# A change to a kernel

A Trainium2 kernel in raw Bass. Each change is traced through the code before it is run; then its result is given, and at the end why.

## The inputs

From the reference program:

~~~python
kernel_name = 'mk_gnn_preln_d1_gnn_r32_bf7e59'
~~~

The reference program's inputs, by name, type and shape:

~~~text
x: float32 [3125, 128]
src: int32 [103125]
dst: int32 [103125]
L0_gnn_Wq: float32 [2, 128, 128]
L0_gnn_bq: float32 [2, 128]
L0_gnn_Wk: float32 [2, 128, 128]
L0_gnn_bk: float32 [2, 128]
L0_gnn_Wv: float32 [2, 128, 128]
L0_gnn_bv: float32 [2, 128]
L0_gnn_Wo: float32 [2, 128, 128]
L0_gnn_bo: float32 [2, 128]
L0_gnn_Wpos: float32 [2, 128, 128]
L0_gnn_bpos: float32 [2, 128]
L0_gnn_Wdeg: float32 [2, 1, 128]
L0_gnn_bdeg: float32 [2, 128]
L0_gnn_ln1_g: float32 [2, 128]
L0_gnn_ln1_b: float32 [2, 128]
L0_gnn_ln2_g: float32 [2, 128]
L0_gnn_ln2_b: float32 [2, 128]
L0_gnn_W1: float32 [2, 128, 512]
L0_gnn_b1: float32 [2, 512]
L0_gnn_W2: float32 [2, 512, 128]
L0_gnn_b2: float32 [2, 128]
~~~

## The kernel

This version passes the check below. Parts that the changes do not touch are left out, as marked.

~~~python
from contextlib import ExitStack
import numpy as np
import concourse.bass as bass
from concourse import mybir
F32 = mybir.dt.float32
BF16 = mybir.dt.bfloat16
I32 = mybir.dt.int32
U32 = mybir.dt.uint32
U8 = mybir.dt.uint8
ALU = mybir.AluOpType
ACT = mybir.ActivationFunctionType
AX = mybir.AxisListType.X
ENG = mybir.EngineType
P = 128
N, D, H, L, FF = 3125, 128, 8, 2, 512
HD = D // H
E = 103125
BLOCKS = -(-N // P)
NP = BLOCKS * P
TAIL = N - (BLOCKS - 1) * P
TILES = -(-E // P)
G = 4
RING = 8
OH = 4
STEPS = TILES - 1 + BLOCKS
GROUPS = -(-STEPS // G)
STEPS_P = GROUPS * G
TILES_P = STEPS_P - (BLOCKS - 1)
SC = -(-STEPS_P // P)
TC = -(-TILES_P // P)
BODY = 4
BODIES = GROUPS // BODY
FC = FF // P
STEP_CONSTS = 8
CONSTS = 22
KV = 2 * D
AGG = D + H
LO = 64
HI = NP // LO
RANKED = BLOCKS - 1
CHUNK_SIZES = (3, 3, 3, 3, 3, 3, 3, 2, 2)
CHUNKS = [(sum(CHUNK_SIZES[:c]), size) for c, size in enumerate(CHUNK_SIZES)]
NCH = len(CHUNKS)
CB = max(CHUNK_SIZES)
def ready(c):
    last = CHUNKS[c][0] + CHUNKS[c][1]
    return GROUPS if last == BLOCKS else -(-(last * (STEPS_P - 2) // RANKED) // G)
READY = [ready(c) for c in range(NCH)]
BASE = [r + 1 for r in READY]
HT = 52
HSTEPS = -(-TILES // HT)
HE = HSTEPS * HT
W_POS, W_QKV, W_O, W_1, W_2 = 0, D, 4 * D, 5 * D, 5 * D + FF
W_COLS = W_2 + FC * D
V_G1, V_B1, V_G2, V_B2, V_POS, V_DEG, V_FF = range(W_COLS, W_COLS + 7)
W_ALL = V_FF + FC
R_QKV, R_O, R_2 = 0, 3 * D, 4 * D
R_ALL = 5 * D
DVE_NORM, DVE_O, DVE_LN2, DVE_Y, DVE_LN1, DVE_POS, DVE_QKV, DVE_SCORES, DVE_Q2, DVE_LOOP, DVE_Q3 = 0, 2, 4, 9, 11, 13, 14, 16, 17, 18, 19
PE_OUT, PE_O, PE_LN2, PE_FF, PE_Y, PE_LN1, PE_POS, PE_QKV = 1, 2, 5, 6, 8, 12, 13, 14
ACT_OUT, ACT_STD2, ACT_LN2, ACT_FF, ACT_STD1, ACT_LN1, ACT_Q1, ACT_LOOP, ACT_Q2 = 1, 3, 5, 6, 10, 12, 16, 17, 18
SP_OUT, SP_TABLE = 10, 16
SLOTS = BASE[-1] + DVE_Q3 + 1
def step_of(n):
    return n // GROUPS, n % GROUPS
def gathers(n):
    return min(G, STEPS - n % GROUPS * G)
def landed(n):
    return 16 * sum(gathers(k) for k in range(n % RING, n + 1, RING))
def blocks_by(c):
    return CHUNKS[c][0] + CHUNKS[c][1]
def turn_numbers():
    turns, used = {}, [0] * 8
    def use(phase, c, what, k):
        turns[phase, c, what] = (k, used[k])
        used[k] += 1
    for c in range(NCH):
        use(0, c, "ln1", 1 + 2 * (c % 2))
        use(0, c, "pos", 4 + c % 2)
        for j in range(CHUNKS[c][1]):
            use(0, c, f"p{j}", 6 + (CHUNKS[c][0] + j) % 2)
    for phase in range(1, L + 1):
        for s in range(SLOTS):
            for c in range(NCH):
                a, b = (4, 6) if c == NCH - 1 else (3, 1) if c == NCH - 2 else (1, 3)
                at = s - BASE[c]
                if at == PE_OUT:
                    use(phase, c, "out", a)
                elif at == PE_O:
                    use(phase, c, "o", b)
                elif at == PE_LN2:
# ... lines 92 to 97 left out
                if phase < L:
# ... lines 99 to 102 left out
                    elif at == PE_QKV:
                        use(phase, c, "p0", a)
                        use(phase, c, "p1", b)
                    elif at == PE_QKV + 1 and CHUNKS[c][1] == 3:
                        use(phase, c, "p2", a)
    return turns
TURN = turn_numbers()
def build(nc, x_in, src_flat, src_tiles, dst_tiles, dst_last, weights, rows, wdeg_in, out):
    with ExitStack() as ctx:
        def sb(name, shape, dt=F32):
            return ctx.enter_context(nc.sbuf_tensor(name, shape, dt))
        def sem(name):
            return ctx.enter_context(nc.semaphore(name))
        bank = [ctx.enter_context(nc.psum_tensor(f"bank{i}", [P, 512], F32)) for i in range(8)]
        kv_table = [nc.dram_tensor(f"kv_table{l}", [NP, KV], F32, kind="Internal").ap() for l in range(L)]
        rel_table = nc.dram_tensor("rel_table", [SC * P, P], BF16, kind="Internal").ap()
# ... lines 119 to 125 left out
        w = [sb(f"w{l}", [P, W_ALL]) for l in range(L)]
        row = [sb(f"row{l}", [P, R_ALL]) for l in range(L)]
        wdeg = sb("wdeg", [1, L, D])
        pos_bias = sb("pos_bias", [P, L])
        x0 = sb("x0", [P, BLOCKS, D])
        x = sb("x", [P, BLOCKS, D])
        xn = sb("xn", [P, 2, CB, D])
        xnT = sb("xnT", [P, 2, CB * P])
        qkv = sb("qkv", [P, 2, CB, 3 * D])
        hT = sb("hT", [P, FC, CB * P])
        qp = sb("qp", [P, BLOCKS, 3, D], BF16)
        qres = sb("qres", [P, 2, CB, D])
        agg = sb("agg", [P, BLOCKS, AGG])
        stats = sb("stats", [P, BLOCKS, 6])
        mv = sb("mv", [P, BLOCKS, 2])
        std = sb("std", [P, BLOCKS])
        rstd = sb("rstd", [P, BLOCKS])
        shift = sb("shift", [P, BLOCKS])
        x_sums = sb("x_sums", [P, 2, BLOCKS])
        loop_prod = sb("loop_prod", [P, CB, D])
        loop_att = sb("loop_att", [P, BLOCKS * H])
        loop_nan = sb("loop_nan", [P, BLOCKS * H], U8)
        rsum = sb("rsum", [P, BLOCKS, H])
        degrow = sb("degrow", [1, NP])
        rel = sb("rel", [P, SC * P])
        srcidx = sb("srcidx", [P, SC * P], U32)
        rankrow = sb("rankrow", [1, SC * P], I32)
        relT = sb("relT", [P, 2, BODY, G * P], BF16)
        apart = sb("apart", [P, G * P], BF16)
        kvr = sb("kvr", [P, RING, G, KV])
        onehot = sb("onehot", [P, OH, G, P])
        onehotT = sb("onehotT", [P, 2, G, P], BF16)
        prod = sb("prod", [P, G, D])
        att = sb("att", [P, 2, G * H])
        attc = sb("attc", [P, 2, G * H])
        attnan = sb("attnan", [P, 2, G * H], U8)
        msg = sb("msg", [P, 2, G, AGG])
        last_i = sb("last_i", [P, TC], I32)
        last_f = sb("last_f", [P, TC])
        thr = sb("thr", [P, BLOCKS - 1])
        below = sb("below", [P, BLOCKS - 1, TC])
        count = sb("count", [P, BLOCKS - 1])
        first = sb("first", [P, BLOCKS + 1])
        number = sb("number", [P, BLOCKS])
        number128 = sb("number128", [P, BLOCKS])
        pinned = sb("pinned", [P, BLOCKS])
        size = sb("size", [P, BLOCKS])
        key = sb("key", [P, BLOCKS])
        smaller = sb("smaller", [P, BLOCKS, BLOCKS])
        sized = sb("sized", [P, BLOCKS, BLOCKS])
        rank = sb("rank", [P, BLOCKS])
        begin = sb("begin", [P, BLOCKS])
        end = sb("end", [P, BLOCKS])
        ahead = sb("ahead", [P, BLOCKS])
        perm = sb("perm", [P, BLOCKS])
        permrow = sb("permrow", [1, BLOCKS], I32)
        stepno = sb("stepno", [P, SC])
        ended = sb("ended", [P, SC, BLOCKS])
        inside = sb("inside", [P, SC, BLOCKS])
        steprank = sb("steprank", [P, SC])
        block128 = sb("block128", [P, SC])
        tile_f = sb("tile_f", [P, SC])
        tileno = sb("tileno", [P, SC], U32)
        rankT = sb("rankT", [SC, P], I32)
        half_of = sb("half_of", [HI, BLOCKS])
        halfno = sb("halfno", [HI, 1])
# ... lines 192 to 199 left out
        degR = sb("degR", [HI, LO])
        src_nat = qkv[:].rearrange("p u b c -> p (u b c)")[:, 0:HE].bitcast(I32)
        spare = agg[:].rearrange("p b c -> p (b c)")
        low_i = spare[:, 0:HE].bitcast(I32)
        high_i = spare[:, HE:2 * HE].bitcast(I32)
        squares = agg[:, :, 0:D]
        spare = qp[:].rearrange("p b k c -> p (b k c)")
        low = spare[:, 0:HE]
        high = spare[:, HE:2 * HE]
        oh_low = spare[:, 2 * HE:2 * HE + 2 * LO * HT].rearrange("p (u n t) -> p u n t", u=2, t=HT)
        spare = kvr[:].rearrange("p r g c -> p (r g c)")
        step_dst, step_src = (spare[:, k * SC * P:(k + 1) * SC * P].bitcast(I32) for k in range(2))
        step_dst_f, step_src_f = (spare[:, k * SC * P:(k + 1) * SC * P] for k in (2, 3))
        xn_all = spare[:, 0:NP].rearrange("p (b c) -> p b c", c=D)
        spare_bf = spare[:, 4 * SC * P:].bitcast(BF16)
        digit = spare_bf[:, 0:LO * HT].rearrange("p (n t) -> p n t", t=HT)
        oh_high = spare_bf[:, LO * HT:(LO + 2 * HI) * HT].rearrange("p (u n t) -> p u n t", u=2, t=HT)
        rel_bf = prod[:].rearrange("p j d -> p (j d)")[:, 0:SC * P // 2].bitcast(BF16)
        s_x = sem("s_x")
        s_last = sem("s_last")
# ... lines 220 to 232 left out
        s_halfperm = sem("s_halfperm")
        s_rows = sem("s_rows")
        s_rows_f = sem("s_rows_f")
        s_rowsT_ps = sem("s_rowsT_ps")
# ... lines 237 to 262 left out
        s_xn_all = sem("s_xn_all")
# ... lines 264 to 268 left out
        s_rsum = sem("s_rsum")
        s_norm = sem("s_norm")
        s_var2 = sem("s_var2")
        s_std2 = sem("s_std2")
        s_rstd2 = sem("s_rstd2")
        s_xn2 = sem("s_xn2")
        s_var1 = sem("s_var1")
        s_std1 = sem("s_std1")
        s_rstd1 = sem("s_rstd1")
        s_xn1 = sem("s_xn1")
        s_q1 = sem("s_q1")
        s_r1 = sem("s_r1")
        s_q2 = sem("s_q2")
        s_q3 = sem("s_q3")
        s_table = [sem(f"s_table{u}") for u in range(2)]
        s_loop_att = sem("s_loop_att")
        s_loop_ex = sem("s_loop_ex")
        s_agg0 = sem("s_agg0")
        s_out = sem("s_out")
        s_rel_bf = sem("s_rel_bf")
        s_rel_table = sem("s_rel_table")
        s_relT = [sem(f"s_relT{u}") for u in range(2)]
        s_apart = sem("s_apart")
        s_kv = [sem(f"s_kv{r}") for r in range(RING)]
        s_oh = sem("s_oh")
        s_ohT = sem("s_ohT")
        s_qe = sem("s_qe")
        s_prod = sem("s_prod")
        s_att = sem("s_att")
        s_clip = sem("s_clip")
        s_attc = sem("s_attc")
        s_ex = sem("s_ex")
        s_den = sem("s_den")
        s_msg = sem("s_msg")
        s_agg_ps = sem("s_agg_ps")
        s_agg = sem("s_agg")
        def blocks_of(t, c):
            b0, nb = CHUNKS[c]
            return t[:, b0:b0 + nb, :]
        def bank_blocks(phase, c, what):
            return bank[TURN[phase, c, what][0]][:, 0:CHUNKS[c][1] * D].rearrange("p (b c) -> p b c", c=D)
        def bank_cols(phase, c, what):
            return bank[TURN[phase, c, what][0]][:, 0:CHUNKS[c][1] * P]
        def full(phase, c, what):
            k, before = TURN[phase, c, what]
            return s_full[k], before + 1
        def read(phase, c, what):
            k, before = TURN[phase, c, what]
            return s_read[k], before + 1
        def buffer(phase, c):
            return (phase * NCH + c) % 2
        def stored(m):
            return 16 * sum(CHUNKS[k % NCH][1] for k in range(m % 2, m + 1, 2))
        def last_p(c):
            return f"p{CHUNKS[c][1] - 1}"
        def agg_bank(n, j):
            return bank[4 + 2 * (n % 2) + j // 2][:, j % 2 * AGG:(j % 2 + 1) * AGG]
        ex = bank[0][:, G * H:2 * G * H]
        iota_ps = bank[0][:, P:2 * P]
        b2_ps = bank[0][:, 2 * P:3 * P]
        bo_ps = bank[0][:, 3 * P:4 * P]
        def read_ranks(engine, n):
            g = n % GROUPS
            return nc.values_load_multi_w_load_instructions(rankrow[0:1, g * G:(g + 1) * G], engines=(engine,), min_val=0, max_val=BLOCKS - 1,
                                                            skip_runtime_bounds_check_because="a count of the blocks whose steps have ended")[1]
        def read_perm(engine, b0, nb, top=BLOCKS - 1):
            return nc.values_load_multi_w_load_instructions(permrow[0:1, b0:b0 + nb], engines=(engine,), min_val=0, max_val=top,
                                                            skip_runtime_bounds_check_because="the number of the block that has a rank")[1]
        program = ctx.enter_context(nc.Block())
        @program.sync
        def _(sp):
            sp.dma_start(last_i[:], dst_last).then_inc(s_last, 16)
            sp.dma_start(src_nat, src_flat).then_inc(s_src, 16)
            for l in range(L):
                sp.dma_start(w[l][:], weights[l]).then_inc(s_w, 16)
                sp.dma_start(row[l][:], rows[l:l + 1, :].broadcast_to([P, R_ALL])).then_inc(s_w, 16)
            sp.dma_start(wdeg[:], wdeg_in).then_inc(s_w, 16)
            sp.wait_ge(s_perm, 1)
            by_block = x_in.rearrange("(b p) c -> p b c", p=P)
            for b0, nb in CHUNKS:
                for j, b in enumerate(read_perm(ENG.SP, b0, nb)):
                    sp.dma_start(x0[:, b0 + j:b0 + j + 1, :], by_block[:, bass.ds(b, 1), :]).then_inc(s_x, 16)
            sp.wait_ge(s_rankT, 1)
            sp.dma_start(rankrow[0:1, :].rearrange("a (c i) -> a c i", i=P), rankT[:].rearrange("c (a i) -> c a i", a=1)).then_inc(s_rankrow, 16)
            sp.wait_ge(s_rel_bf, 1)
            sp.dma_start(rel_table.rearrange("(c p) e -> p c e", p=P), rel_bf.rearrange("p (c e) -> p c e", e=P)).then_inc(s_rel_table, 16)
            sp.wait_ge(s_rel_table, 16)
            def rel_rows(body):
                if body >= 2:
                    sp.wait_ge(s_ohT, (body - 1) * BODY)
                steps = body % BODIES * BODY * G
                sp.dma_start(relT[:, body % 2, :, :].rearrange("p r c -> p (r c)"),
                             rel_table[steps:steps + BODY * G, :].rearrange("(a s) e -> a (s e)", a=1).broadcast_to([P, BODY * G * P])).then_inc(s_relT[body % 2], 16)
            rel_rows(0)
            rel_rows(1)
            sp.wait_ge(s_degR, 1)
            sp.dma_start(degrow[0:1, :].rearrange("a (c i) -> a c i", i=LO), degR[:].rearrange("c (a i) -> c a i", a=1)).then_inc(s_degrow, 16)
            def store_table(l, c):
                b0, nb = CHUNKS[c]
                blocks = read_perm(ENG.SP, b0, nb)
                sp.wait_ge(*read(l, c, last_p(c)))
                table = kv_table[l].rearrange("(b p) c -> p b c", p=P)
                for j, b in enumerate(blocks):
                    sp.dma_start(table[:, bass.ds(b, 1), :], qkv[:, buffer(l, c), j:j + 1, D:3 * D]).then_inc(s_table[buffer(l, c)], 16)
            def store_out(c):
                b0, nb = CHUNKS[c]
                ranks = read_perm(ENG.SP, b0, min(nb, RANKED - b0), RANKED - 1)
                sp.wait_ge(*read(L, c, "y"))
                by_block = out[0:RANKED * P, :].rearrange("(b p) c -> p b c", p=P)
                for j, b in enumerate(ranks):
                    sp.dma_start(by_block[:, bass.ds(b, 1), :], x[:, b0 + j:b0 + j + 1, :]).then_inc(s_out, 16)
                if blocks_by(c) == BLOCKS:
                    sp.dma_start(out[RANKED * P:N, :], x[0:TAIL, RANKED, :]).then_inc(s_out, 16)
            for c in range(NCH):
                store_table(0, c)
            for l in range(L):
                for s in range(SLOTS):
                    if s < GROUPS and s % BODY == 2 and l * BODIES + s // BODY + 2 < L * BODIES:
                        rel_rows(l * BODIES + s // BODY + 2)
                    for c in range(NCH):
                        if l + 1 < L and s - BASE[c] == SP_TABLE:
                            store_table(l + 1, c)
                        if l + 1 == L and s - BASE[c] == SP_OUT:
                            store_out(c)
            sp.wait_ge(s_out, 16 * BLOCKS)
        @program.gpsimd
        def _(pool):
            def iota(t, pattern, base, per_partition=0):
                pool.iota(t, pattern, base=base, channel_multiplier=per_partition, allow_small_or_imprecise_dtypes=True).then_inc(s_const, 1)
            iota(thr[:], [[P, BLOCKS - 1]], P)
            iota(number[:], [[1, BLOCKS]], 0)
            iota(pinned[:, 0:RANKED], [[1, RANKED]], 0)
            iota(stepno[:], [[P, SC]], 0, 1)
            pool.memset(pinned[:, RANKED:BLOCKS], 1e6).then_inc(s_const, 1)
            pool.memset(first[:, 0:1], 0.0).then_inc(s_const, 1)
            pool.memset(first[:, BLOCKS:BLOCKS + 1], float(TILES_P - 1)).then_inc(s_const, 1)
            pool.memset(ones[:], 1.0).then_inc(s_const, 1)
            pool.memset(ident[:], 0.0).then_inc(s_const, 1)
            iota(number128[:], [[P, BLOCKS]], 0)
            iota(digit, [[1, LO], [0, HT]], 0)
            iota(iota_free[:], [[1, P]], 0)
            for t, value in ((valid, 1.0), (half_of, 1.0), (eps, 1e-5), (zeros, 0.0)):
                pool.memset(t[:], value).then_inc(s_const, 1)
            iota(minus_p[:], [[0, 1]], 0, -1)
# ... lines 413 to 419 left out
            pool.wait_ge(s_tileno, 1)
            for rows_of, tiles in ((step_dst, dst_tiles), (step_src, src_tiles)):
                for c in range(SC):
                    pool.indirect_dma_start(rows_of[:, c * P:(c + 1) * P], None, tiles, bass.IndirectOffsetOnAxis(ap=tileno[:, c:c + 1], axis=0)).then_inc(s_rows, 16)
            pool.wait_ge(s_rows, 16 * 2 * SC)
            pool.tensor_copy(step_dst_f, step_dst).then_inc(s_rows_f, 1)
            pool.tensor_copy(step_src_f, step_src).then_inc(s_rows_f, 1)
            pool.wait_ge(s_rows_f, 1)
            pool.wait_ge(s_block128, 1)
            by_step = step_dst_f.rearrange("p (c e) -> p c e", e=P)
            pool.tensor_tensor(by_step, by_step, block128[:].unsqueeze(2).broadcast_to([P, SC, P]), ALU.subtract).then_inc(s_rows_f, 1)
            pool.wait_ge(s_rows_f, 3)
            pool.tensor_copy(rel_bf, step_dst_f).then_inc(s_rel_bf, 1)
            pool.wait_ge(s_w, 16 * (2 * L + 1))
            pool.wait_ge(s_relu, BLOCKS)
            pool.tensor_tensor(x0[:], x0[:], row[L - 1][:, R_2:R_2 + D].unsqueeze(1).broadcast_to([P, BLOCKS, D]), ALU.add).then_inc(s_x0, 1)
            pool.wait_ge(s_xn_all, BLOCKS)
            pool.tensor_tensor(x[:], x[:], row[0][:, R_O:R_O + D].unsqueeze(1).broadcast_to([P, BLOCKS, D]), ALU.add).then_inc(s_bo, 1)
            pool.wait_ge(s_rowsT, 4)
            for n in range(L * GROUPS):
                l, g = step_of(n)
                if g == 0:
                    for u in range(2):
                        pool.wait_ge(s_table[((l + 1) * NCH - 1 - u) % 2], stored((l + 1) * NCH - 1 - u))
                if n >= RING:
                    pool.wait_ge(s_msg, n - RING + 1)
                for j in range(gathers(n)):
                    step = g * G + j
                    pool.indirect_dma_start(kvr[:, n % RING, j, :], None, kv_table[l], bass.IndirectOffsetOnAxis(ap=srcidx[:, step:step + 1], axis=0)).then_inc(s_kv[n % RING], 16)
        @program.tensor
        def _(pe):
# ... lines 451 to 454 left out
            def hist_step(k, buf, start=False, stop=False):
                pe.wait_ge(s_hist_oh, k + 1)
                for t in range(HT):
                    mm = pe.matmul(bank[2][0:LO, 0:HI], oh_low[:, buf, :, t], oh_high[:, buf, :, t], start=start and t == 0, stop=stop and t == HT - 1)
                mm.then_inc(s_hist_mm, 1)
            def turn_rows(which, k):
                rows_f = (step_dst_f, step_src_f)[which]
                for c in range(k * 4, min(SC, (k + 1) * 4)):
                    mm = pe.transpose(bank[4 + 2 * which + k][:, c % 4 * P:(c % 4 + 1) * P], rows_f[:, c * P:(c + 1) * P], ident[:])
                mm.then_inc(s_rowsT_ps, 1)
            for k in range(HSTEPS):
                hist_step(k, k % 2, start=k == 0, stop=k == HSTEPS - 1)
                if k == 3:
                    pe.wait_ge(s_steprank, 1)
                    pe.transpose(bank[1][0:SC, 0:P], steprank[:], ident[:]).then_inc(s_rankT_ps, 1)
                if k == HSTEPS - 6:
                    pe.wait_ge(s_rows_f, 3)
                    for which in range(2):
                        for half in range(2):
                            turn_rows(which, half)
            pe.wait_ge(s_deg, 1)
            pe.transpose(bank[2][0:HI, 0:LO], deg[:], ident[0:LO, 0:LO]).then_inc(s_degT_ps, 1)
# ... lines 477 to 481 left out
            def claim(phase, c, what):
                k, before = TURN[phase, c, what]
                if before:
                    pe.wait_ge(s_read[k], before)
            def turn(phase, c, which):
# ... lines 487 to 490 left out
                elif phase:
                    pe.wait_ge(s_xn1, (phase - 1) * BLOCKS + blocks_by(c))
                else:
                    pe.wait_ge(s_xn_all, blocks_by(c))
                claim(phase, c, which)
                b0, nb = CHUNKS[c]
                for j in range(nb):
                    source = xn[:, buffer(phase, c), j, :] if phase else xn_all[:, b0 + j, :]
                    mm = pe.transpose(bank_cols(phase, c, which)[:, j * P:(j + 1) * P], source, ident[:])
                mm.then_inc(full(phase, c, which)[0], 1)
            def pos(phase, c):
                pe.wait_ge(*read(phase, c, "ln1"))
                claim(phase, c, "pos")
                b0, nb = CHUNKS[c]
                o = bank_cols(phase, c, "pos")
                pe.matmul(o, w[phase][:, W_POS:W_POS + D], xnT[:, buffer(phase, c), 0:nb * P], start=True, stop=False)
                pe.matmul(o, wdeg[0:1, phase, :], degrow[0:1, b0 * P:(b0 + nb) * P], start=False, stop=True).then_inc(full(phase, c, "pos")[0], 1)
            def project(phase, c, j):
                pe.wait_ge(*read(phase, c, "pos"))
                claim(phase, c, f"p{j}")
                k = TURN[phase, c, f"p{j}"][0]
                pe.matmul(bank[k][:, 0:3 * D], xnT[:, buffer(phase, c), j * P:(j + 1) * P], w[phase][:, W_QKV:W_QKV + 3 * D], start=True, stop=True).then_inc(s_full[k], 1)
            def attention_out(phase, c):
                l = phase - 1
                pe.wait_ge(*read(phase, c, "out"))
                claim(phase, c, "o")
                for j in range(CHUNKS[c][1]):
                    mm = pe.matmul(bank_blocks(phase, c, "o")[:, j, :], xnT[:, buffer(phase, c), j * P:(j + 1) * P], w[l][:, W_O:W_O + D], start=True, stop=True)
                mm.then_inc(full(phase, c, "o")[0], 1)
            def hidden(phase, c, f):
                l = phase - 1
                pe.wait_ge(*read(phase, c, "ln2"))
                claim(phase, c, f"f{f}")
                pe.matmul(bank_cols(phase, c, f"f{f}"), w[l][:, W_1 + f * P:W_1 + (f + 1) * P], xnT[:, buffer(phase, c), 0:CHUNKS[c][1] * P], start=True, stop=True).then_inc(full(phase, c, f"f{f}")[0], 1)
            def ff_out(phase, c, blocks, done):
                l = phase - 1
                if 0 in blocks:
                    pe.wait_ge(*read(phase, c, f"f{FC - 2}"))
                    pe.wait_ge(*read(phase, c, f"f{FC - 1}"))
                    claim(phase, c, "y")
                for j in blocks:
                    for f in range(FC):
                        mm = pe.matmul(bank_blocks(phase, c, "y")[:, j, :], hT[:, f, j * P:(j + 1) * P], w[l][:, W_2 + f * D:W_2 + (f + 1) * D], start=f == 0, stop=f == FC - 1)
                if done:
                    mm.then_inc(full(phase, c, "y")[0], 1)
            def dense_parts(phase, s):
                for c in range(NCH):
# ... lines 538 to 550 left out
                    elif at == PE_Y:
                        ff_out(phase, c, range(2), nb == 2)
                    elif at == PE_Y + 1 and nb == 3:
                        ff_out(phase, c, range(2, 3), True)
                    if phase < L:
# ... lines 556 to 559 left out
                        elif at == PE_QKV:
                            project(phase, c, 0)
                            project(phase, c, 1)
                        elif at == PE_QKV + 1 and nb == 3:
                            project(phase, c, 2)
            def edge_q(n):
                ranks = read_ranks(ENG.PE, n)
                pe.wait_ge(s_ohT, n + 1)
                if n:
                    pe.wait_ge(s_prod, n)
                for j in range(G):
                    for part in range(3):
                        mm = pe.matmul(bank[2][:, j * D:(j + 1) * D], onehotT[:, n % 2, j, :],
                                       qp[:, bass.ds(ranks[j], 1), part, :].rearrange("p a c -> p (a c)"), start=part == 0, stop=part == 2)
                mm.then_inc(s_qe, 1)
            def edge_sum(n):
                pe.wait_ge(s_msg, n + 1)
                pe.wait_ge(s_den, n + 1)
                pe.wait_ge(s_oh, n + 1)
                for j in range(G):
                    mm = pe.matmul(agg_bank(n, j), onehot[:, n % OH, j, :], msg[:, n % 2, j, :], start=True, stop=True)
                mm.then_inc(s_agg_ps, 1)
# ... lines 582 to 595 left out
            for l in range(L):
                pe.wait_ge(s_q3, (l + 1) * NCH)
                edge_q(l * GROUPS)
                for s in range(SLOTS):
                    n = l * GROUPS + s
                    if s + 1 < GROUPS:
                        edge_q(n + 1)
                    if 1 <= s <= GROUPS:
                        edge_sum(n - 1)
                    dense_parts(l + 1, s)
        @program.scalar
        def _(act):
            def root_var(s_var, var, source, target, s_done):
                act.wait_ge(s_var, var)
                act.activation(target, source, ACT.Sqrt, bias=eps[:]).then_inc(s_done, 1)
# ... lines 611 to 613 left out
            act.copy(high, high_i).then_inc(s_digits, 1)
            act.wait_ge(s_const, CONSTS)
            act.wait_ge(s_x, 16 * BLOCKS)
            for b in range(BLOCKS):
                act.activation(x[:, b, :], x0[:, b, :], ACT.Identity, accum_out=x_sums[:, 0, b:b + 1]).then_inc(s_sums_in, 1)
            act.wait_ge(s_mean_in, 1)
            for b in range(BLOCKS):
                act.activation(x[:, b, :], x0[:, b, :], ACT.Square, bias=shift[:, b:b + 1], accum_out=x_sums[:, 1, b:b + 1]).then_inc(s_sums_in, 1)
            root_var(s_var_in, 1, mv[:, :, 1], std[:], s_std)
            act.wait_ge(s_shift, 1)
            for b in range(BLOCKS):
                act.activation(x[:, b, :], x0[:, b, :], ACT.Relu, bias=shift[:, b:b + 1], scale=rstd[:, b:b + 1], accum_out=x_sums[:, 0, b:b + 1]).then_inc(s_relu, 1)
            act.wait_ge(s_relu, BLOCKS)
            act.wait_ge(s_digits, 2)
            for b in range(BLOCKS):
                act.activation(squares[:, b, :], x[:, b, :], ACT.Square, accum_out=x_sums[:, 1, b:b + 1]).then_inc(s_squares, 1)
            root_var(s_var0, 1, mv[:, :, 1], std[:], s_std)
            for which, table in enumerate((rel, srcidx)):
                for k in range(2):
                    act.wait_ge(s_rowsT_ps, 2 * which + k + 1)
                    cols = slice(k * 4 * P, min(SC, (k + 1) * 4) * P)
                    act.copy(table[:, cols], bank[4 + 2 * which + k][:, 0:cols.stop - cols.start]).then_inc(s_rowsT, 1)
            act.wait_ge(s_rowsT, 4)
            act.wait_ge(s_rel_bf, 1)
            act.wait_ge(s_shift, 2)
            for b in range(BLOCKS):
                act.activation(xn_all[:, b, :], x[:, b, :], ACT.Identity, bias=shift[:, b:b + 1], scale=rstd[:, b:b + 1]).then_inc(s_xn_all, 1)
            act.wait_ge(s_degsum_ps, 1)
            act.activation(degstd[:], bank[0][:, 0:1], ACT.Sqrt, scale=1.0 / (N - 1)).then_inc(s_degstd, 1)
            def untranspose(phase, c, which):
                act.wait_ge(*full(phase, c, which))
                if phase == 0 and c >= 2:
                    act.wait_ge(*full(0, c - 2, last_p(c - 2)))
                target = xnT[:, buffer(phase, c), 0:CHUNKS[c][1] * P]
                s_done = read(phase, c, which)[0]
                if which == "out":
                    act.copy(target, bank_cols(phase, c, which)).then_inc(s_done, 1)
                elif which == "ln2":
                    wl = w[phase - 1]
                    act.activation(target, bank_cols(phase, c, which), ACT.Identity, bias=wl[:, V_B2:V_B2 + 1], scale=wl[:, V_G2:V_G2 + 1]).then_inc(s_done, 1)
                else:
                    wl = w[phase]
                    act.activation(target, bank_cols(phase, c, which), ACT.Identity, bias=wl[:, V_B1:V_B1 + 1], scale=wl[:, V_G1:V_G1 + 1]).then_inc(s_done, 1)
            def q_first(phase, c):
                act.wait_ge(*read(phase, c, last_p(c)))
                act.copy(blocks_of(qp[:, :, 0, :], c), qkv[:, buffer(phase, c), 0:CHUNKS[c][1], 0:D]).then_inc(s_q1, 1)
            def q_second(phase, c):
                act.wait_ge(s_r1, phase * NCH + c + 1)
                act.copy(blocks_of(qp[:, :, 1, :], c), qres[:, buffer(phase, c), 0:CHUNKS[c][1], :]).then_inc(s_q2, 1)
            def loop_exp(phase, c):
                b0, nb = CHUNKS[c]
                act.wait_ge(s_loop_att, phase * NCH + c + 1)
                act.activation(agg[:, b0:b0 + nb, D:AGG], loop_att[:, b0 * H:(b0 + nb) * H].rearrange("p (b h) -> p b h", h=H), ACT.Exp).then_inc(s_loop_ex, 1)
            def gelu(phase, c, f):
                l, nb = phase - 1, CHUNKS[c][1]
                act.wait_ge(*full(phase, c, f"f{f}"))
                if f == 0 and c:
                    act.wait_ge(*full(phase, c - 1, "y"))
                elif f == 0 and phase > 1:
                    act.wait_ge(*full(phase - 1, NCH - 1, "y"))
                act.activation(hT[:, f, 0:nb * P], bank_cols(phase, c, f"f{f}"), ACT.Gelu, bias=w[l][:, V_FF + f:V_FF + f + 1]).then_inc(read(phase, c, f"f{f}")[0], 1)
# ... lines 675 to 700 left out
            def edge_spread(n):
                r = n % BODY
                if r == 0:
                    act.wait_ge(s_relT[n // BODY % 2], 16 * (n // BODY // 2 + 1))
                if n:
                    act.wait_ge(s_ohT, n)
                act.activation(apart[:], relT[:, n // BODY % 2, r, :], ACT.Abs, bias=minus_p[:]).then_inc(s_apart, 1)
                act.wait_ge(s_apart, n + 1)
                if n >= 2:
                    act.wait_ge(s_qe, n - 1)
                act.activation(onehotT[:, n % 2, :, :].rearrange("p j e -> p (j e)"), apart[:], ACT.Relu, bias=1.0, scale=-1.0).then_inc(s_ohT, 1)
            def edge_exp(n):
                act.wait_ge(s_attc, n + 1)
                act.activation(ex, attc[:, n % 2, :], ACT.Exp).then_inc(s_ex, 1)
                if n >= 2:
                    act.wait_ge(s_agg_ps, n - 1)
                act.activation(msg[:, n % 2, :, D:AGG], attc[:, n % 2, :].rearrange("p (j h) -> p j h", h=H), ACT.Exp).then_inc(s_den, 1)
# ... lines 718 to 728 left out
            for l in range(L):
                for s in range(SLOTS):
                    n = l * GROUPS + s
                    if s < GROUPS:
                        edge_exp(n)
                        if n + 2 < L * GROUPS:
                            edge_spread(n + 2)
                    dense_parts(l + 1, s)
        @program.vector
        def _(dve):
            links = [0]
            def link(instruction):
                links[0] += 1
                instruction.then_inc(s_chain, 1)
                dve.wait_ge(s_chain, links[0])
            def hist_step(k):
                if k >= 2:
                    dve.wait_ge(s_hist_mm, k - 1)
                for oh, values, count_of in ((oh_low, low, LO), (oh_high, high, HI)):
                    ins = dve.tensor_tensor(oh[:, k % 2, :, :], digit[:, 0:count_of, :], values[:, k * HT:(k + 1) * HT].unsqueeze(1).broadcast_to([P, count_of, HT]), ALU.is_equal)
                ins.then_inc(s_hist_oh, 1)
            def scale_and_shift(n):
                dve.wait_ge(s_std, n + 1)
                dve.reciprocal(rstd[:], std[:]).then_inc(s_rstd, 1)
                dve.wait_ge(s_rstd, n + 1)
                dve.scalar_tensor_tensor(out=shift[:], in0=mv[:, :, 0], scalar=-1.0, in1=rstd[:], op0=ALU.mult, op1=ALU.mult).then_inc(s_shift, 1)
            def input_mean():
                dve.wait_ge(s_sums_in, BLOCKS)
                dve.tensor_scalar(shift[:], x_sums[:, 0, :], -1.0 / D, None, ALU.mult).then_inc(s_mean_in, 1)
                dve.tensor_scalar(mv[:, :, 0], x_sums[:, 0, :], 1.0 / D, None, ALU.mult)
            def input_var():
                dve.wait_ge(s_sums_in, 2 * BLOCKS)
                dve.tensor_scalar(mv[:, :, 1], x_sums[:, 1, :], 1.0 / D, None, ALU.mult).then_inc(s_var_in, 1)
            def first_layer_var():
                dve.wait_ge(s_squares, BLOCKS)
                link(dve.tensor_scalar(x_sums[:], x_sums[:], 1.0 / D, None, ALU.mult))
                link(dve.tensor_tensor(shift[:], x_sums[:, 0, :], x_sums[:, 0, :], ALU.mult))
                dve.tensor_copy(mv[:, :, 0], x_sums[:, 0, :])
                dve.tensor_tensor(mv[:, :, 1], x_sums[:, 1, :], shift[:], ALU.subtract).then_inc(s_var0, 1)
            def by_block(t, n, size_of=BLOCKS):
                return t.unsqueeze(1).broadcast_to([P, n, size_of])
            def rank_blocks():
                dve.wait_ge(s_first_ps, 1)
# ... lines 772 to 777 left out
                link(dve.tensor_reduce(begin[:], sized[:], AX, ALU.add))
                link(dve.tensor_tensor(smaller[:], by_block(rank[:], BLOCKS), number[:].unsqueeze(2).broadcast_to([P, BLOCKS, BLOCKS]), ALU.is_equal))
                link(dve.tensor_tensor(smaller[:], smaller[:], by_block(number[:], BLOCKS), ALU.mult))
                link(dve.tensor_reduce(perm[:], smaller[:], AX, ALU.add))
                dve.tensor_copy(permrow[:], perm[0:1, :]).then_inc(s_perm, 1)
            def place_steps():
                link(dve.tensor_tensor(end[:], begin[:], size[:], ALU.add))
                link(dve.tensor_tensor(ahead[:], first[:, 0:BLOCKS], begin[:], ALU.subtract))
                steps = stepno[:].unsqueeze(2).broadcast_to([P, SC, BLOCKS])
                link(dve.tensor_tensor(ended[:], by_block(end[:], SC), steps, ALU.is_le))
                dve.tensor_reduce(steprank[:], ended[:], AX, ALU.add).then_inc(s_steprank, 1)
# ... lines 789 to 793 left out
                link(dve.tensor_tensor(tile_f[:], tile_f[:], stepno[:], ALU.add))
                dve.tensor_scalar(tileno[:], tile_f[:], float(TILES_P - 1), None, ALU.min).then_inc(s_tileno, 1)
                link(dve.tensor_tensor(inside[:], inside[:], by_block(number128[:], SC), ALU.mult))
                dve.tensor_reduce(block128[:], inside[:], AX, ALU.add).then_inc(s_block128, 1)
            def place_degrees():
                link(dve.tensor_tensor(moved[:], rank[0:HI, :], number[0:HI, :], ALU.subtract))
                link(dve.tensor_tensor(moved[:], moved[:], half_of[:], ALU.mult))
                link(dve.tensor_reduce(halfrank[:], moved[:], AX, ALU.add))
                link(dve.scalar_tensor_tensor(out=halfrank[:], in0=halfrank[:], scalar=2.0, in1=halfno[:], op0=ALU.mult, op1=ALU.add))
                dve.tensor_scalar(halfperm[:], iota_free[0:HI, 0:HI], halfrank[:], None, ALU.is_equal).then_inc(s_halfperm, 1)
# ... lines 804 to 814 left out
            for k in range(HSTEPS):
# ... lines 816 to 820 left out
                elif k == 4:
                    dve.wait_ge(s_rankT_ps, 1)
                    dve.tensor_copy(rankT[:], bank[1][0:SC, 0:P]).then_inc(s_rankT, 1)
                elif k == 5:
                    input_mean()
# ... lines 826 to 847 left out
            for l in range(L):
                link(dve.tensor_tensor(pos_bias[:, l:l + 1], w[l][:, V_POS:V_POS + 1], w[l][:, V_DEG:V_DEG + 1], ALU.add))
                link(dve.tensor_scalar(w[l][:, W_QKV:W_QKV + D], w[l][:, W_QKV:W_QKV + D], HD ** -0.5, None, ALU.mult))
                link(dve.tensor_scalar(row[l][:, R_QKV:R_QKV + D], row[l][:, R_QKV:R_QKV + D], HD ** -0.5, None, ALU.mult))
            def by_head(t):
                return t.rearrange("p b (h d) -> p b h d", d=HD)
            stats_done = [0]
            def norm_stats(c, s_var):
                b0, nb = CHUNKS[c]
                for b in range(b0, b0 + nb):
                    dve.bn_stats(stats[:, b, :], x[:, b, :]).then_inc(s_stats, 1)
                stats_done[0] += nb
                dve.wait_ge(s_stats, stats_done[0])
                for b in range(b0, b0 + nb):
                    dve.bn_aggr(mv[:, b, :], stats[:, b, :]).then_inc(s_var, 1)
            def normalise(phase, c, s_root, s_inverse, s_done):
                b0, nb = CHUNKS[c]
                m = (phase - 1) * NCH + c + 1
                dve.wait_ge(s_root, m)
                dve.reciprocal(rstd[:, b0:b0 + nb], std[:, b0:b0 + nb]).then_inc(s_inverse, 1)
                dve.wait_ge(s_inverse, m)
                for j in range(nb):
                    b = b0 + j
                    dve.tensor_scalar(xn[:, buffer(phase, c), j, :], x[:, b, :], mv[:, b, 0:1], rstd[:, b:b + 1], ALU.subtract, ALU.mult).then_inc(s_done, 1)
                dve.wait_ge(s_done, (phase - 1) * BLOCKS + b0 + nb)
            def attention_norm(phase, c):
                b0, nb = CHUNKS[c]
                l, m = phase - 1, (phase - 1) * NCH + c + 1
                dve.wait_ge(s_agg, l * STEPS_P + READY[c] * G)
                dve.reciprocal(rsum[:, b0:b0 + nb, :], agg[:, b0:b0 + nb, D:AGG]).then_inc(s_rsum, 1)
                dve.wait_ge(s_rsum, m)
                dve.tensor_tensor(by_head(xn[:, buffer(phase, c), 0:nb, :]), by_head(blocks_of(agg[:, :, 0:D], c)),
                                  rsum[:, b0:b0 + nb, :].unsqueeze(3).broadcast_to([P, nb, H, HD]), ALU.mult).then_inc(s_norm, 1)
            def add_to_x(phase, c, which):
                dve.wait_ge(*full(phase, c, which))
                dve.tensor_tensor(blocks_of(x, c), blocks_of(x, c), bank_blocks(phase, c, which), ALU.add).then_inc(read(phase, c, which)[0], 1)
                dve.wait_ge(*read(phase, c, which))
            def add_b2(phase, c, n):
                if phase < L:
                    dve.wait_ge(s_ex, n + 1)
                    dve.tensor_tensor(blocks_of(x, c), blocks_of(x, c), b2_ps.unsqueeze(1).broadcast_to([P, CHUNKS[c][1], D]), ALU.add).then_inc(s_b2, 1)
                else:
                    dve.tensor_tensor(blocks_of(x, c), blocks_of(x, c), blocks_of(x0, c), ALU.add).then_inc(s_b2, 1)
                dve.wait_ge(s_b2, (phase - 1) * NCH + c + 1)
            def add_bo(phase, c, n):
                dve.wait_ge(s_ex, n + 1)
                dve.tensor_tensor(blocks_of(x, c), blocks_of(x, c), bo_ps.unsqueeze(1).broadcast_to([P, CHUNKS[c][1], D]), ALU.add).then_inc(s_bo, 1)
                dve.wait_ge(s_bo, 1 + (phase - 1) * NCH + c + 1)
            def position(phase, c):
                dve.wait_ge(*full(phase, c, "pos"))
                cols = xnT[:, buffer(phase, c), 0:CHUNKS[c][1] * P]
                dve.scalar_tensor_tensor(out=cols, in0=bank_cols(phase, c, "pos"), scalar=pos_bias[:, phase:phase + 1], in1=cols, op0=ALU.add, op1=ALU.add).then_inc(read(phase, c, "pos")[0], 1)
            def qkv_bias(phase, c, j):
                k = TURN[phase, c, f"p{j}"][0]
                m = phase * NCH + c
                dve.wait_ge(*full(phase, c, f"p{j}"))
                if j == 0 and m >= 2:
                    dve.wait_ge(s_table[m % 2], stored(m - 2))
                    dve.wait_ge(s_q1, m - 1)
                    dve.wait_ge(s_agg0, m - 1)
                dve.tensor_tensor(qkv[:, buffer(phase, c), j, :], bank[k][:, 0:3 * D], row[phase][:, R_QKV:R_QKV + 3 * D], ALU.add).then_inc(s_read[k], 1)
            def q_rest(phase, c):
                m, nb, u = phase * NCH + c, CHUNKS[c][1], buffer(phase, c)
                dve.wait_ge(s_q1, m + 1)
                if m >= 2:
                    dve.wait_ge(s_q3, m - 1)
                dve.tensor_tensor(qres[:, u, 0:nb, :], qkv[:, u, 0:nb, 0:D], blocks_of(qp[:, :, 0, :], c), ALU.subtract).then_inc(s_r1, 1)
            def q_third(phase, c):
                m, nb, u = phase * NCH + c, CHUNKS[c][1], buffer(phase, c)
                dve.wait_ge(s_q2, m + 1)
                dve.tensor_tensor(blocks_of(qp[:, :, 2, :], c), qres[:, u, 0:nb, :], blocks_of(qp[:, :, 1, :], c), ALU.subtract).then_inc(s_q3, 1)
            def loop_scores(phase, c):
                b0, nb = CHUNKS[c]
                u = buffer(phase, c)
                dve.wait_ge(*read(phase, c, last_p(c)))
                cols = slice(b0 * H, (b0 + nb) * H)
                link(dve.tensor_tensor(loop_prod[:, 0:nb, :], qkv[:, u, 0:nb, 0:D], qkv[:, u, 0:nb, D:2 * D], ALU.mult))
                link(dve.tensor_reduce(loop_att[:, cols], loop_prod[:, 0:nb, :].rearrange("p b (h d) -> p (b h) d", d=HD), AX, ALU.add))
                link(dve.tensor_tensor(loop_nan[:, cols], loop_att[:, cols], loop_att[:, cols], ALU.not_equal))
                link(dve.tensor_scalar(loop_att[:, cols], loop_att[:, cols], -50.0, 50.0, ALU.max, ALU.min))
                dve.copy_predicated(loop_att[:, cols], loop_nan[:, cols], zeros[:, 0:nb * H]).then_inc(s_loop_att, 1)
            def loop_values(phase, c):
                b0, nb = CHUNKS[c]
                dve.wait_ge(s_loop_ex, phase * NCH + c + 1)
                dve.tensor_tensor(by_head(agg[:, b0:b0 + nb, 0:D]), by_head(qkv[:, buffer(phase, c), 0:nb, 2 * D:3 * D]),
                                  agg[:, b0:b0 + nb, D:AGG].unsqueeze(3).broadcast_to([P, nb, H, HD]), ALU.mult).then_inc(s_agg0, 1)
            def dense_parts(phase, s):
                n = (phase - 1) * GROUPS + min(s, GROUPS - 1)
                for c in range(NCH):
                    at, nb = s - BASE[c], CHUNKS[c][1]
# ... lines 938 to 949 left out
                    if phase < L:
                        if at == DVE_LN1:
                            normalise(phase, c, s_std1, s_rstd1, s_xn1)
                            add_bo(phase, c, n)
                        elif at == DVE_POS:
                            position(phase, c)
                        elif at == DVE_QKV:
                            qkv_bias(phase, c, 0)
                            qkv_bias(phase, c, 1)
                        elif at == DVE_QKV + 1 and nb == 3:
                            qkv_bias(phase, c, 2)
                        elif at == DVE_SCORES:
                            loop_scores(phase, c)
                        elif at == DVE_Q2:
                            q_rest(phase, c)
                        elif at == DVE_LOOP:
                            loop_values(phase, c)
                        elif at == DVE_Q3:
                            q_third(phase, c)
            def edge_onehot(n):
                g = n % GROUPS
                if n >= OH:
                    dve.wait_ge(s_agg_ps, n - OH + 1)
                dve.tensor_tensor(onehot[:, n % OH, :, :], iota_ps.unsqueeze(1).broadcast_to([P, G, P]),
                                  rel[:, g * G:(g + 1) * G].unsqueeze(2).broadcast_to([P, G, P]), ALU.is_equal).then_inc(s_oh, 1)
            def edge_prod(n):
                dve.wait_ge(s_kv[n % RING], landed(n))
                dve.wait_ge(s_qe, n + 1)
                dve.tensor_tensor(prod[:], kvr[:, n % RING, :, 0:D], bank[2][:].rearrange("p (j c) -> p j c", c=D), ALU.mult).then_inc(s_prod, 1)
            def edge_att(n):
                dve.wait_ge(s_prod, n + 1)
                dve.tensor_reduce(att[:, n % 2, :], prod[:].rearrange("p j (h d) -> p (j h) d", d=HD), AX, ALU.add).then_inc(s_att, 1)
            def edge_clip(n):
                dve.wait_ge(s_att, n + 1)
                dve.tensor_tensor(attnan[:, n % 2, :], att[:, n % 2, :], att[:, n % 2, :], ALU.not_equal)
                dve.tensor_scalar(attc[:, n % 2, :], att[:, n % 2, :], -50.0, 50.0, ALU.max, ALU.min).then_inc(s_clip, 1)
            def edge_guard(n):
                dve.wait_ge(s_clip, n + 1)
                dve.copy_predicated(attc[:, n % 2, :], attnan[:, n % 2, :], zeros[:, 0:G * H]).then_inc(s_attc, 1)
            def edge_msg(n):
                dve.wait_ge(s_ex, n + 1)
                dve.tensor_tensor(by_head(msg[:, n % 2, :, 0:D]), by_head(kvr[:, n % RING, :, D:KV]),
                                  ex.rearrange("p (j h) -> p j h", h=H).unsqueeze(3).broadcast_to([P, G, H, HD]), ALU.mult).then_inc(s_msg, 1)
            def edge_add(n, j, ranks):
                if j == 0:
                    dve.wait_ge(s_agg_ps, n + 1)
                dve.wait_ge(s_agg, n * G + j)
                target = agg[:, bass.ds(ranks[j], 1), :].rearrange("p a c -> p (a c)")
                dve.tensor_tensor(target, target, agg_bank(n, j), ALU.add).then_inc(s_agg, 1)
            def edge_iteration(n):
                g = n % GROUPS
                ranks = read_ranks(ENG.DVE, n - 2) if g >= 2 else None
                def add(j):
                    if g >= 2:
                        edge_add(n - 2, j, ranks)
# ... lines 1005 to 1012 left out
                add(3)
                if n + 2 < L * GROUPS:
                    edge_onehot(n + 2)
                edge_guard(n)
            for source, target in ((iota_free[:], iota_ps), (row[0][:, R_2:R_2 + D], b2_ps), (row[1][:, R_O:R_O + D], bo_ps)):
                dve.tensor_copy(target, source).then_inc(s_bias_ps, 1)
            dve.wait_ge(s_bias_ps, 3)
# ... lines 1020 to 1036 left out
            for l in range(L):
                dve.wait_ge(s_agg0, (l + 1) * NCH)
                for s in range(SLOTS):
                    n = l * GROUPS + s
                    if s < GROUPS:
                        edge_iteration(n)
                    elif s == GROUPS:
                        edge_msg(n - 1)
                        for k in (n - 2, n - 1):
                            ranks = read_ranks(ENG.DVE, k)
                            for j in range(G):
                                edge_add(k, j, ranks)
                    dense_parts(l + 1, s)
OUT_SHAPE = (N, D)
def kernel(**inputs):
    import concourse.bacc as bacc
    from concourse.bass_utils import run_bass_kernel_spmd
    def get(name):
        return np.asarray(inputs["L0_gnn_" + name])
    x_pad = np.concatenate([np.asarray(inputs["x"]), np.zeros((NP - N, D), np.float32)])
    pad = TILES_P * P - E
    src_tiles = np.concatenate([np.asarray(inputs["src"]), np.full(pad, NP - 1, np.int32)]).reshape(TILES_P, P)
    dst_tiles = np.concatenate([np.asarray(inputs["dst"]), np.full(pad, NP, np.int32)]).reshape(TILES_P, P)
    src_flat = np.concatenate([np.asarray(inputs["src"]), np.full(HE * P - E, NP - 1, np.int32)]).reshape(P, HE)
    dst_last = np.full((TC * P,), NP, np.int32)
    dst_last[:TILES_P] = dst_tiles[:, P - 1]
    dst_last = np.ascontiguousarray(dst_last.reshape(TC, P).T)
# ... lines 1064 to 1074 left out
    args = {k: nc.dram_tensor(k, a.shape, mybir.dt.from_np(a.dtype), kind="ExternalInput").ap() for k, a in arrays.items()}
    out = nc.dram_tensor("out", OUT_SHAPE, F32, kind="ExternalOutput").ap()
    build(nc, out=out, **args)
    result = run_bass_kernel_spmd(nc, [arrays], core_ids=[0])
    return result.results[0]["out"]
~~~

## The check

Each version is built for the chip and then run in the instruction-level simulator with its race detector on. The run must end, and the outputs must be finite and agree with the reference within bounds. A version can fail by a data race, a semaphore race, a deadlock, NaN or inf, wrong values, a read of memory that it has not written, or a refusal by the build. The simulator fills memory that was never written with NaN and refuses most reads of bytes that still belong to an earlier tile.

## Change 1, to the kernel above

~~~diff
--- before.py
+++ after.py
@@ -63,8 +63,17 @@
 SLOTS = BASE[-1] + DVE_Q3 + 1
 def step_of(n):
     return n // GROUPS, n % GROUPS
+ROW_GROUPS = 16
+ROW_STEPS = ROW_GROUPS * G
+ROW_LOADS = 8
+ROW_SEMS = 4
+def by_rows(n):
+    g = n % GROUPS
+    return g % ROW_GROUPS == ROW_GROUPS - 1 and g * G + G <= STEPS
+def row_number(n):
+    return sum(by_rows(k) for k in range(n))
 def gathers(n):
-    return min(G, STEPS - n % GROUPS * G)
+    return G - 1 if by_rows(n) else min(G, STEPS - n % GROUPS * G)
 def landed(n):
     return 16 * sum(gathers(k) for k in range(n % RING, n + 1, RING))
 def blocks_by(c):
@@ -150,6 +159,7 @@
         rel = sb("rel", [P, SC * P])
         srcidx = sb("srcidx", [P, SC * P], U32)
         rankrow = sb("rankrow", [1, SC * P], I32)
+        srcrow = sb("srcrow", [P // ROW_STEPS, SC * P], I32)
         relT = sb("relT", [P, 2, BODY, G * P], BF16)
         apart = sb("apart", [P, G * P], BF16)
         kvr = sb("kvr", [P, RING, G, KV])
@@ -290,6 +300,8 @@
         s_relT = [sem(f"s_relT{u}") for u in range(2)]
         s_apart = sem("s_apart")
         s_kv = [sem(f"s_kv{r}") for r in range(RING)]
+        s_srcrow = sem("s_srcrow")
+        s_by_row = [sem(f"s_by_row{k}") for k in range(ROW_SEMS)]
         s_oh = sem("s_oh")
         s_ohT = sem("s_ohT")
         s_qe = sem("s_qe")
@@ -350,6 +362,8 @@
                     sp.dma_start(x0[:, b0 + j:b0 + j + 1, :], by_block[:, bass.ds(b, 1), :]).then_inc(s_x, 16)
             sp.wait_ge(s_rankT, 1)
             sp.dma_start(rankrow[0:1, :].rearrange("a (c i) -> a c i", i=P), rankT[:].rearrange("c (a i) -> c a i", a=1)).then_inc(s_rankrow, 16)
+            sp.wait_ge(s_rows, 16 * 2 * SC)
+            sp.dma_start(srcrow[:], step_src[ROW_STEPS - 1::ROW_STEPS, :]).then_inc(s_srcrow, 16)
             sp.wait_ge(s_rel_bf, 1)
             sp.dma_start(rel_table.rearrange("(c p) e -> p c e", p=P), rel_bf.rearrange("p (c e) -> p c e", e=P)).then_inc(s_rel_table, 16)
             sp.wait_ge(s_rel_table, 16)
@@ -379,12 +393,30 @@
                     sp.dma_start(by_block[:, bass.ds(b, 1), :], x[:, b0 + j:b0 + j + 1, :]).then_inc(s_out, 16)
                 if blocks_by(c) == BLOCKS:
                     sp.dma_start(out[RANKED * P:N, :], x[0:TAIL, RANKED, :]).then_inc(s_out, 16)
+            def fetch_rows(n, half):
+                l, g = step_of(n)
+                if half == 0:
+                    for u in range(2):
+                        sp.wait_ge(s_table[((l + 1) * NCH - 1 - u) % 2], stored((l + 1) * NCH - 1 - u))
+                    sp.wait_ge(s_msg, n - RING + 1)
+                chunk, row = divmod(g * G + G - 1, P)
+                row //= ROW_STEPS
+                for p0 in range(half * P // 2, (half + 1) * P // 2, ROW_LOADS):
+                    sources = nc.values_load_multi_w_load_instructions(srcrow[row:row + 1, chunk * P + p0:chunk * P + p0 + ROW_LOADS], engines=(ENG.SP,), min_val=0, max_val=NP - 1,
+                                                                       skip_runtime_bounds_check_because="the number of a node")[1]
+                    for i, node in enumerate(sources):
+                        sp.dma_start(kvr[p0 + i:p0 + i + 1, n % RING, G - 1, :], kv_table[l][bass.ds(node, 1), :]).then_inc(s_by_row[row_number(n) % ROW_SEMS], 16)
             for c in range(NCH):
                 store_table(0, c)
+            sp.wait_ge(s_srcrow, 16)
             for l in range(L):
                 for s in range(SLOTS):
                     if s < GROUPS and s % BODY == 2 and l * BODIES + s // BODY + 2 < L * BODIES:
                         rel_rows(l * BODIES + s // BODY + 2)
+                    for half in range(2):
+                        n = l * GROUPS + s + RING - BODY * half
+                        if s + RING - BODY * half < GROUPS and by_rows(n):
+                            fetch_rows(n, half)
                     for c in range(NCH):
                         if l + 1 < L and s - BASE[c] == SP_TABLE:
                             store_table(l + 1, c)
@@ -974,6 +1006,9 @@
                                   rel[:, g * G:(g + 1) * G].unsqueeze(2).broadcast_to([P, G, P]), ALU.is_equal).then_inc(s_oh, 1)
             def edge_prod(n):
                 dve.wait_ge(s_kv[n % RING], landed(n))
+                if by_rows(n):
+                    k = row_number(n)
+                    dve.wait_ge(s_by_row[k % ROW_SEMS], 16 * P * (k // ROW_SEMS + 1))
                 dve.wait_ge(s_qe, n + 1)
                 dve.tensor_tensor(prod[:], kvr[:, n % RING, :, 0:D], bank[2][:].rearrange("p (j c) -> p j c", c=D), ALU.mult).then_inc(s_prod, 1)
             def edge_att(n):
~~~

### Trace

1. The hunks in order.
- Helpers: new constants `ROW_GROUPS`, `ROW_STEPS`, `ROW_LOADS`, `ROW_SEMS`; `by_rows`, `row_number`; `gathers` gives `G - 1` for chosen groups, which also alters `landed` and the Pool gather loop.
- `srcrow`, a new SBUF tensor [2, SC * P] int32.
- `s_srcrow` and four `s_by_row` semaphores.
- SP prologue: a wait on `s_rows`, then a DMA from `step_src` (which lies in `kvr` storage) to `srcrow`.
- SP: `fetch_rows` loads row numbers from `srcrow` and issues 64 DMAs per half from `kv_table[l]` into `kvr[..., G - 1, :]`.
- SP main loop: a wait on `s_srcrow` after the stores, and calls of `fetch_rows`.
- DVE: `edge_prod` waits on `s_by_row`.

2. Sizes. TILES = 806, BLOCKS = 25, STEPS = 830, GROUPS = 208, STEPS_P = 832, SC = 7, RING = 8, NP = 3200. `by_rows` holds for g = 15, 31, ..., 191. At g = 207, 207 * 4 + 4 = 832 > 830, so it fails. That makes 12 groups a layer and 24 in all.

3. Does the Pool count still match `landed`? Both go through `gathers(n)`. For n = 15 (slot 7), `landed(15)` = 16 * (4 + 3) = 112, and Pool issues 4 gathers at n = 7 and 3 at n = 15. The omitted gather is always j = 3, which is the `G - 1` slot that SP fills. Counts agree.

4. Are the row numbers the right ones? Gathers give step c * 128 + p its row at partition p, chunk c of `step_src`. `step_src[63::64]` takes partitions 63 and 127. For g = 15, the step is 63: chunk 0, row 63 // 64 = 0. For g = 31, step 127: chunk 0, row 1. For g = 191, step 767: divmod by 128 gives (5, 127), row 1. The column `chunk * P + p0 + i` is edge p0 + i, the partition that `srcidx[:, step]` would have fed after its transpose. The source slice has shape [2, 896], the same as `srcrow`; the values agree.

5. Does the `edge_prod` wait count right? Each fetched group issues 2 * 8 * 8 = 128 DMAs, each +16 on semaphore k % 4, so 2048 per use. k = 0 waits for 2048, k = 4 for 4096, k = 23 on semaphore 3 for 16 * 128 * 6 = 12288. Could a later group's increments on the same semaphore fill an earlier count? k + 4 is 64 groups on, and its first half is issued only after `sp.wait_ge(s_msg, n - RING + 1)`, by which time the earlier group's `edge_msg`, and so its `edge_prod` wait, is past. That closes it.

6. Is the slot free when `fetch_rows` writes it? For n = 15 the previous holder of slot 7 is n = 7; its last reader is `edge_msg(7)`, and SP waits `s_msg` >= 8. Half 1 is issued on the same SP stream after half 0, so it inherits the wait. The table bytes are ordered by the `s_table` waits, the same two counts that Pool uses. Fine.

7. Can SP stall itself? Half 0 for g = 15 comes at s = 7 and needs `s_msg` 8. Group 7 and the spreads up to n = 9 need relT bodies 0 to 2; bodies 0 and 1 are loaded in the prologue and body 2 at s = 2. Half 1 comes at s = 11. At g = 191, half 0 at s = 183 needs spreads up to about group 185, in body 46, which SP issued at s = 178. For l = 1, n = 223, the `s_table` counts come from stores at BASE + 16 = 225 in layer 0, inside SLOTS = 229, which precede on SP. No cycle shows.

8. Space: `srcrow` adds 3584 bytes per partition. The printed large tensors (kvr 32768, qp 19200, agg 13600, w 13392, x, x0 and degrow 12800 each, and the rest) come to roughly 200000 bytes against the 208 KiB usable, but lines 119 to 125 and 192 to 199 are left out, so no exact total can be formed. Growth is small.

9. Is a register load from partition 1 of `srcrow` legal? It is an address-based load with an aligned int32 start; the Trainium skill does not say of any partition limit for it. That leaves it unsettled, but it is a minor doubt.

10. Now the life of the bytes `step_src`. `spare = kvr[:].rearrange(...)`; `step_src` is k = 1, columns 896 to 1791 of `kvr`. The writer is Pool's gathers, and SP waits `s_rows` >= 16 * 2 * 7 = 224, all of them, so the new read follows its writes. Who overwrites those columns next? `xn_all = spare[:, 0:NP]` covers columns 0 to 3199; ACT writes blocks b = 7 to 13 over 896 to 1791, in `act.activation(xn_all[:, b, :], ...)`.

11. What orders the new read before that write? ACT's printed waits just ahead are `s_rowsT` >= 4, `s_rel_bf` >= 1 and `s_shift` >= 2. `s_rowsT` follows PE's transposes of `step_dst_f` and `step_src_f`, which need `s_rows_f` >= 3 from Pool. `s_rel_bf` is Pool's copy. `s_shift` is DVE's statistics chain, fed by ACT's sums over x0. None waits on `s_srcrow`. Its sole waiter is `sp.wait_ge(s_srcrow, 16)`, after all `store_table(0, c)`.

12. Could ACT depend on SP in some other way? SP's x0 loads and weights were issued before the `srcrow` DMA, so their semaphores say nothing of it. The next SP actions are `s_rel_bf`, then the `rel_table` DMA; `s_rel_table` is waited on by SP itself, and relT is used by the edge loop, not by xn_all. Even issue is unordered. And the Trainium skill's DMA page says two DMAs, even on one queue, are ordered only by the completion semaphore, so no later SP DMA's completion would vouch for this one.

13. Do left-out lines rescue it? The diff touches none of them, and `s_srcrow` is new, so no unseen line can wait on it. `store_table` depends on qkv, which comes after xn_all, so the wait at SP's loop is downstream of the overwrite. Pool's first gathers into slots 0 and 1 of `kvr` (columns 896 to 1791 again) wait `s_table` and `s_rowsT`, and are likewise unordered with the read.

14. Weighing. Row indices, counts, ring reuse and SP progress hold. The fault is a write-after-read on `kvr` storage: the `srcrow` DMA on SP reads `step_src` while ACT's `xn_all` activations write the same bytes with no semaphore between. The order is missing on every schedule, and it comes early, before the main loop; wrong row numbers would be only a consequence of it. The forecast is that the race detector reports a data race there.

Verdict before the run: it fails with a data race (chance of passing: 6 in 100).

### Result

The version failed with a data race.

~~~text
RaceCondition: Single-core race (core 0)
WRITE(kvr) without proper synchronization with prior op READ(kvr) that updates s_srcrow to 16, but this WRITE only waited on s_srcrow >= 0. The prior op is SDMA packets on HWDGE queue of SP (qSPDynamicHW) engines 0,1 (#33 on engine 0).
Prior Instruction I-247 :  SP DMACopy wait:S[s_rows]>=224 out=[dt.int32@srcrow_set:[[896, 2], [1, 896]]] in=[dt.int32@kvr_set+516992:[[524288, 2], [1, 896]]] queue=qSPDynamicHW mode=Copy oob_is_err=True cce_op=AluOpType.bypass single_packet=False ant_dge_precooked=False  update:S[s_srcrow]+=16
Current Instruction I-72879 : ACT Activation out=[dt.float32@kvr_set+896:[[8192, 128], [1, 128]]] in=[dt.float32@x_set+896:[[3200, 128], [1, 128]], dt.float32@shift_set+7:[[25, 128], [1, 1]], dt.float32@rstd_set+7:[[25, 128], [1, 1]], 0] func=ActivationFunctionType.Identity  update:S[s_xn_all]++1
~~~

## Trying a fix

Steps 10 and 11 found this fault. I-247 is SP's `srcrow` DMA: offset 516992 = 63 * 8192 + 896. I-72879 is ACT's `xn_all` write of block 7, at 896. ACT must wait for `s_srcrow` 16, the DMA's full count, before that loop.

~~~diff
--- before.py
+++ after.py
@@ -668,4 +668,5 @@
             act.wait_ge(s_rowsT, 4)
             act.wait_ge(s_rel_bf, 1)
+            act.wait_ge(s_srcrow, 16)
             act.wait_ge(s_shift, 2)
             for b in range(BLOCKS):
~~~

All `xn_all` writes now follow the completed read, and the later gathers into `kvr` follow them through the chain to `s_table`. SP reaches the DMA after `s_perm`, `s_rankT` and `s_rows`, none of which needs `xn_all`, so no cycle appears. No bytes or semaphores are added. The remaining risk is a fault the early stop hid in `fetch_rows`: the register load from partition 1, or the 2048 counts per group. Both look sound, so a pass is likely. Chance of passing: 87 in 100.

The patched version passed the check.

The run confirms that the race is gone and that the added wait brings no deadlock; the patched version was not run on a chip. It cures the fault and keeps the whole change. It gives up any overlap of the DMA with blocks 0 to 6 of `xn_all`, which end at column 895; a wait just before block 7 would also do. The claims that no cycle appears and that later gathers follow rest partly on left-out lines.

## Why change 1 failed

The rule, from the message and the code, is that a write over bytes a DMA reads must be ordered after that read; a wait for that DMA's full completion count is the direct way. ACT's waits on `s_rowsT` and `s_rel_bf` protected these bytes before the change: they cover Pool's copy out of `step_src`, then its one reader in the printed lines. The Trainium skill's DMA page gives the full increment of 16 as the point where all data has landed.

A chip is exposed too: nothing orders the engines, so a late DMA could read normalised floats as node numbers, with the bounds check skipped. How often that would happen is not run.

The trace in hindsight. Steps 10 to 12 decided it: the overlap of `step_src` with `xn_all` blocks 7 to 13, and ACT's waits without `s_srcrow`.

Step 5 is false in part: "k + 4 is 64 groups on" holds within a layer, but k = 8 is n = 143 and k = 12 is n = 223, 80 apart; its conclusion stands.

Steps 7 and 11 lean on left-out lines (`edge_iteration`, the calls of `scale_and_shift`). The open doubts, the register load from partition 1 in step 9 and the space in step 8, are settled for the build and simulator by the patched version; on a chip they are not run. Step 12 is false in part: within one queue of one DMA engine, a later packet's write does come after an earlier packet's read. The completion of a later SP DMA with writes on engines 0 and 1 would therefore vouch for this read. The step's conclusion stands, since none of ACT's printed waits ahead of the `xn_all` loop is for such a DMA.

Step 13 is false where it calls Pool's first gathers unordered with the read. They wait for the table stores, which SP issues later on the same queue and which, with 128 partitions, use all 16 engines, 0 and 1 among them. The gathers are no second fault, even without the patch.

To carry over. When a change adds a reader to a buffer that is a view of shared storage, list every later writer through the other views and check that each is ordered after the new read, by the new reader's own completion semaphore or by another order that holds. Waits written for the older readers need not cover it.
